# A change to a kernel

A Trainium2 kernel in raw Bass. Each change is traced through the code before it is run; then its result is given, and at the end why.

## The inputs

From the reference program:

~~~python
kernel_name = 'mk_seq_postln_d2_jaxref_r8_4fcd9f'
~~~

The reference program's inputs, by name, type and shape:

~~~text
L0_attn_x: float32 [4, 512, 128]
L0_attn_W_qkv: float32 [384, 128]
L0_attn_W_out: float32 [128, 128]
L0_ffn_shared_w1: float32 [512, 128]
L0_ffn_shared_w2: float32 [128, 512]
L0_ffn_experts_w1: float32 [8, 512, 128]
L0_ffn_experts_w2: float32 [8, 128, 512]
L0_ffn_gate_w: float32 [8, 128]
L1_attn_norm_w: float32 [128]
L1_attn_W_in: float32 [128, 512]
L1_attn_conv_w: float32 [256, 1, 4]
L1_attn_W_x: float32 [256, 96]
L1_attn_W_dt: float32 [64, 256]
L1_attn_b_dt: float32 [256]
L1_attn_A_log: float32 [256, 16]
L1_attn_D_param: float32 [256]
L1_attn_W_out: float32 [256, 128]
L1_ffn_w_router: float32 [128, 8]
L1_ffn_w_gate: float32 [8, 128, 512]
L1_ffn_w_up: float32 [8, 128, 512]
L1_ffn_w_down: float32 [8, 512, 128]
L1_ffn_ws_gate: float32 [128, 512]
L1_ffn_ws_up: float32 [128, 512]
L1_ffn_ws_down: float32 [512, 128]
~~~

## The kernel

This version passes the check below. Parts that the changes do not touch are left out, as marked.

~~~python
import numpy as np
import concourse.bass as bass
from concourse import mybir
from contextlib import ExitStack, contextmanager
F32 = mybir.dt.float32
BF16 = mybir.dt.bfloat16
I32 = mybir.dt.int32
U32 = mybir.dt.uint32
ALU = mybir.AluOpType
ACT = mybir.ActivationFunctionType
AXX = mybir.AxisListType.X
ds = bass.ds
P = 128
D = 128
NB = 4
S = 512
QT = S // P
T = NB * S
NT = T // P
NE = 8
HID = 512
HB = HID // P
ROUTED = (2 * T + NE * (P - 1)) // P
SLOTS = NT + ROUTED
ROWS = SLOTS * P
EI = 256
EH = EI // P
NS = 16
KC = 4
DTR = 64
BC = 2 * NS
LN_EPS = 1e-5
RMS_EPS = 1e-6
SCALE = float(D) ** -0.5
NEVER = -3.0e38
class Steps:
    def __init__(self, eng, sem):
        self.eng, self.sem, self.n = eng, sem, 0
    def mark(self, ins):
        ins.then_inc(self.sem, 1)
        self.n = self.n + 1
    def link(self, ins):
        self.mark(ins)
        self.eng.wait_ge(self.sem, self.n)
    @contextmanager
    def loop(self, lo, hi, per):
        base = self.n
        with self.eng.Fori(0, hi - lo) as i:
            self.n = base + i * per
            yield i + lo
        self.n = base + (hi - lo) * per
class Share:
    def __init__(self, sem, base):
        self.sem, self.base = sem, base
    def at(self, n):
        return self.sem, n + self.base
def build(nc, a, out):
    ctx = ExitStack()
    with ctx:
        def sb(name, shape, dt=F32):
            return ctx.enter_context(nc.sbuf_tensor(name, shape, dt))
        def sem(name):
            return ctx.enter_context(nc.semaphore(name))
        xs = nc.dram_tensor("xs", (ROWS, D), F32).ap()
        ys = nc.dram_tensor("ys", (ROWS, D), F32).ap()
        x_all = sb("x_all", [P, T])
        ident = sb("ident", [P, P])
        ones = sb("ones", [P, P])
        before = sb("before", [P, P])
# ... lines 70 to 99 left out
        logits = sb("logits", [P, NT, NE])
        rank8 = sb("rank8", [P, NE]); rank8i = sb("rank8i", [P, NE], I32)
        slot_row = sb("slot_row", [P, ROUTED]); slot_rowi = sb("slot_rowi", [P, ROUTED], I32)
        eq = sb("eq", [P, NT, NE]); sc = sb("sc", [P, NT, NE]); l2 = sb("l2", [P, NT, NE])
        oh = [sb(f"oh{k}", [P, NT, NE]) for k in range(2)]
        mm = [sb(f"mm{k}", [P, NT]) for k in range(2)]
        ms = [sb(f"ms{k}", [P, NT]) for k in range(2)]
        mask = sb("mask", [P, NT, NE])
        gap = sb("gap", [P, NT]); egap = sb("egap", [P, NT]); den = sb("den", [P, NT]); zsum = sb("zsum", [P, NT])
        gates = [sb(f"gates{k}", [P, NT]) for k in range(2)]
        carry = sb("carry", [P, NE, NT])
        tot = sb("tot", [P, NE, NT]); incl = sb("incl", [P, NE, NT])
        cnt_i = sb("cnt_i", [P, NE], I32); cnt = sb("cnt", [P, NE]); ends = sb("ends", [P, NE]); offs = sb("offs", [P, NE])
        pos = sb("pos", [P, NT, NE]); posk = sb("posk", [P, NT, NE]); posf = [sb(f"posf{k}", [P, NT]) for k in range(2)]
        rows = [sb(f"rows{k}", [P, NT], U32) for k in range(2)]
        past = sb("past", [P, ROUTED, NE]); slot_ef = sb("slot_ef", [P, ROUTED])
        slot_e = sb("slot_e", [P, SLOTS], I32)
# ... lines 117 to 122 left out
        def area(at, *shape):
            n = int(np.prod(shape))
            v = work[:, at:at + n]
            if len(shape) == 2:
                v = v.rearrange("p (a b) -> p a b", a=shape[0])
            return v
# ... lines 129 to 154 left out
        ps = ctx.enter_context(nc.psum_tensor("ps", [P, 8, 512], F32))
        def bank(k, n=512):
            return ps[:, k, 0:n]
        def tile_of(ap, t):
            return ap[:, ds(t * D, D)]
        def tiles(ap):
            return ap.rearrange("p (q d) -> p q d", d=D)
        def layers(name, per_layer):
            s = sem(name)
            return [Share(s, l * per_layer) for l in range(2)]
        def fills(k):
            return (SLOTS - k + 3) // 4
# ... lines 167 to 175 left out
        stats_set = layers("stats_set", NB); rstd_set = layers("rstd_set", NB)
        normed_set = layers("normed_set", NB); kept = layers("kept", NB)
        xs_stored = layers("xs_stored", 16 * NB)
        nT_ps = layers("nT_ps", NB); nT_set = layers("nT_set", NB)
        logit_ps = layers("logit_ps", NB); logits_set = layers("logits_set", NB)
        mask_set = layers("mask_set", 1); count_ps = layers("count_ps", 1)
        gap_set = layers("gap_set", 1); egap_set = layers("egap_set", 1)
        rows_set = layers("rows_set", 1); scattered = layers("scattered", 16 * 2 * NT)
        xin_loaded_ = [layers(f"xin_loaded{k}", 16 * fills(k)) for k in range(4)]
        xin_loaded = [[r[l] for r in xin_loaded_] for l in range(2)]
        x_ps = layers("x_ps", SLOTS); xT_set = layers("xT_set", SLOTS)
        h_ps = layers("h_ps", SLOTS); th_set = layers("th_set", SLOTS)
        hs_set = layers("hs_set", SLOTS); hT_ps = layers("hT_ps", SLOTS)
        hT_set = layers("hT_set", SLOTS); y_ps = layers("y_ps", SLOTS)
# ... lines 190 to 203 left out
        parts_set = sem("parts_set"); dl_ps = sem("dl_ps"); soft_abs = sem("soft_abs"); soft_exp = sem("soft_exp")
        soft_ln = sem("soft_ln"); soft_fix = sem("soft_fix"); du_set = sem("du_set"); delta_set = sem("delta_set")
        b_ps = sem("b_ps"); c_ps = sem("c_ps"); dA_set = sem("dA_set"); cc_set = sem("cc_set")
        dbu_set = sem("dbu_set"); st_set = sem("st_set"); hc_set = sem("hc_set"); y_sum = sem("y_sum")
        yg_set = sem("yg_set"); o_ps = sem("o_ps"); o_added = sem("o_added")
        block = ctx.enter_context(nc.Block())
        LOOP_LO, LOOP_TRIPS = 1, (SLOTS - 3) // 4
        def slot_steps(loop, step):
            for i in range(-2, LOOP_LO):
                step(0, i)
            with loop as m:
                for k in range(4):
                    step(m, LOOP_LO + k)
            for i in range(LOOP_LO + 4 * LOOP_TRIPS, SLOTS + 1):
                step(0, i)
        def valid(i, n=SLOTS):
            return not isinstance(i, int) or 0 <= i < n
        def wait_pos(eng, s, value):
            if isinstance(value, int) and value <= 0:
                return
            eng.wait_ge(*s.at(value))
        @block.sync
        def _(sp):
            def load_seq(b):
                if not isinstance(b, int):
                    sp.wait_ge(xbT_ps, b)
                sp.dma_start(xb, a["x"][ds(b * S, S), :].rearrange("(q p) d -> p q d", p=P)).then_inc(xb_loaded, 16)
            def load_weights(done, *pairs):
                for dst, name in pairs:
                    sp.dma_start(dst[:], a[name]).then_inc(done, 16)
            load_seq(0)
            load_weights(ld_att, (wq, "wq"), (wk, "wk"), (wv, "wv"), (woT, "woT"))
            load_weights(ld_gate, (gate[0], "gate0"), (gate[1], "gate1"))
            sp.dma_start(x_all[:].rearrange("p (t d) -> p t d", d=D),
                         a["x"].rearrange("(t p) d -> p t d", p=P)).then_inc(ld_x, 16)
            with sp.Fori(1, NB) as b:
                load_seq(b)
            load_weights(ld_ss, (norm_w, "norm_w"), (w_in, "w_in"), (conv, "conv"), (w_dtl, "w_dtl"), (w_bc3, "w_bc3"),
                         (w_dt, "w_dt"), (b_dt, "b_dt"), (a_log, "a_log"), (d_par, "d_par"), (w_out, "w_out"))
            def moe(l):
                with sp.Fori(0, NB) as b:
                    sp.wait_ge(*normed_set[l].at(b + 1))
                    sp.dma_start(xs[ds(b * S, S), :].rearrange("(q p) d -> p q d", p=P),
                                 normed[:, :, :]).then_inc(xs_stored[l].sem, 16)
                sp.wait_ge(*xs_stored[l].at(16 * NB))
                def load(i, k):
                    if not isinstance(i, int) or i >= 4:
                        sp.wait_ge(*x_ps[l].at(i - 3))
                    sp.dma_start(xin[k % 4][:, :], xs[ds(i * P, P), :]).then_inc(xin_loaded[l][k % 4].sem, 16)
                for i in range(4):
                    load(i, i)
                with sp.Fori(0, (NT - 4) // 4) as m:
                    for k in range(4):
                        load(m * 4 + (k + 4), k)
                sp.wait_ge(*scattered[l].at(16 * 2 * NT))
                trips = ROUTED // 4
                with sp.Fori(0, trips) as m:
                    for k in range(4):
                        load(m * 4 + (NT + k), k)
                for i in range(NT + 4 * trips, SLOTS):
                    load(i, i)
                if l == 0:
                    load_weights(ld_f1, (wg, "wg"), (wu, "wu"), (wd, "wd"))
                for k in range(4):
                    sp.wait_ge(*ys_stored[l][k].at(16 * fills(k)))
                sp.dma_start(tiles(shared), ys[0:T, :].rearrange("(t p) d -> p t d", p=P)).then_inc(shared_loaded[l].sem, 16)
            moe(0)
            moe(1)
            with sp.Fori(0, NB) as b:
                sp.wait_ge(*layer_out[1].at(b + 1))
                sp.dma_start(out[ds(b * S, S), :].rearrange("(q p) d -> p q d", p=P),
                             tiles(x_all[:, ds(b * S, S)])).then_inc(out_stored, 16)
            sp.wait_ge(out_stored, 16 * NB)
        @block.tensor
        def _(pe):
            mm_ = nc.tensor.matmul
            tr = nc.tensor.transpose
            pe.wait_ge(ld_att, 64)
            mm_(bank(5, P), wq[:, :], wk[:, :], start=True, stop=True).then_inc(w_ps, 1)
            mm_(bank(6, P), wv[:, :], woT[:, :], start=True, stop=True).then_inc(w_ps, 1)
            pe.wait_ge(consts, 4)
            pe.wait_ge(w_set, 2)
            def project(b):
                pe.wait_ge(xb_loaded, b * 16 + 16)
                for q in range(QT):
                    last = tr(ps[:, 6, q * P:(q + 1) * P], xb[:, q, :], ident[:, :])
                last.then_inc(xbT_ps, 1)
                pe.wait_ge(xbT_set, b + 1)
                mm_(bank(5), wqk[:, :], xbT, start=True, stop=True).then_inc(qm_ps, 1)
                for q in range(QT):
                    last = mm_(ps[:, 6, q * P:(q + 1) * P], xbT[:, q * P:(q + 1) * P], wvo[:, :], start=True, stop=True)
                last.then_inc(v_ps, 1)
            def router(l, b):
                pe.wait_ge(*normed_set[l].at(b + 1))
                for q in range(QT):
                    last = tr(ps[:, 5, q * P:(q + 1) * P], normed[:, q, :], ident[:, :])
                last.then_inc(nT_ps[l].sem, 1)
                pe.wait_ge(*nT_set[l].at(b + 1))
                for q in range(QT):
                    last = mm_(ps[:, 6, q * NE:(q + 1) * NE], normT[:, q * P:(q + 1) * P], gate[l][:, :],
                               start=True, stop=True)
                last.then_inc(logit_ps[l].sem, 1)
                pe.wait_ge(*logits_set[l].at(b + 1))
            def attend(b, first, final):
                pe.wait_ge(qmT_set, b + 1)
                for q in range(QT):
                    mm_(bank(q), qmT[:, q * P:(q + 1) * P], xbT, start=True, stop=True).then_inc(scores_ps, 1)
                pe.wait_ge(v_set, b + 1)
                if not final:
                    project(b + 1)
                def turn(q):
                    pe.wait_ge(probs_set, b * QT + (q + 1))
                    if q > 0 or not first:
                        pe.wait_ge(pT_set, b * QT + q)
                    for k in range(QT):
                        last = tr(ps[:, 7, k * P:(k + 1) * P], probs[:, q, k * P:(k + 1) * P], ident[:, :])
                    last.then_inc(pT_ps, 1)
                def context(q):
                    pe.wait_ge(pT_set, b * QT + (q + 1))
                    if q == 0 and not first:
                        pe.wait_ge(ctx_added, b)
                    for k in range(QT):
                        last = mm_(ps[:, 4, q * P:(q + 1) * P], pT[q % 2][:, k * P:(k + 1) * P],
                                   tile_of(v_all, b * QT + k), start=(k == 0), stop=(k == QT - 1))
                    last.then_inc(ctx_ps, 1)
                turn(0)
                for q in range(QT):
                    if q + 1 < QT:
                        turn(q + 1)
                    context(q)
                if not first:
                    router(0, b - 1)
            project(0)
            attend(0, True, False)
            pe.wait_ge(ld_gate, 32)
            with pe.Fori(1, NB - 1) as b:
                attend(b, False, False)
            attend(NB - 1, False, True)
            router(0, NB - 1)
            def moe(l):
                pe.wait_ge(*mask_set[l].at(1))
                flat = mask[:, :, :].rearrange("p t e -> p (t e)")
                mm_(bank(2, NT * NE), before[:, :], flat, start=True, stop=True)
                mm_(bank(3, NT * NE), ones[:, :], flat, start=True, stop=True).then_inc(count_ps[l].sem, 1)
                pe.wait_ge(*rows_set[l].at(1))
                wa, wb, wc = ((w1, None, w2), (wg, wu, wd))[l]
                hbank = (4, 6)
                pe.wait_ge(*((ld_f0, 32), (ld_f1, 48))[l])
                expert = {}
                def expert_of(i, k):
                    if isinstance(i, int):
                        expert.clear()
                        if i < NT:
                            return NE * HID
                        return pe.value_load(slot_e[0:1, i:i + 1], min_val=0, max_val=NE * HID)
                    if k not in expert:
                        expert[k] = pe.value_load(slot_e[0:1, ds(i, 1)], min_val=0, max_val=NE * HID)
                    return expert[k]
                def step(m, k):
                    i = m * 4 + k
                    x, h, t, y = i + 2, i + 1, i, i - 1
                    if valid(x):
                        q = (k + 2) % 4
                        pe.wait_ge(*xin_loaded[l][q].at((m + (k + 2) // 4 + 1) * 16))
                        wait_pos(pe, xT_set[l], x)
                        tr(bank(0, P), xin[q][:, :], ident[:, :]).then_inc(x_ps[l].sem, 1)
                    if valid(h):
                        p = (k + 1) % 2
                        e = expert_of(h, k + 1)
                        pe.wait_ge(*xT_set[l].at(h + 1))
                        wait_pos(pe, hs_set[l], h - 1)
                        last = mm_(bank(hbank[0] + p), xT[p][:, :], wa[:, ds(e, HID)], start=True, stop=True)
                        if wb is not None:
                            last = mm_(bank(hbank[1] + p), xT[p][:, :], wb[:, ds(e, HID)], start=True, stop=True)
                        last.then_inc(h_ps[l].sem, 1)
                        if not isinstance(h, int) and k < 3:
                            expert_of(h + 1, k + 2)
                    if valid(t):
                        p = k % 2
                        pe.wait_ge(*hs_set[l].at(t + 1))
                        wait_pos(pe, hT_set[l], t - 1)
                        for j in range(HB):
                            last = tr(ps[:, 2 + p, j * P:(j + 1) * P], hs[p][:, j * P:(j + 1) * P], ident[:, :])
                        last.then_inc(hT_ps[l].sem, 1)
                    if valid(y):
                        p = (k - 1) % 2
                        e = expert_of(y, k - 1)
                        pe.wait_ge(*hT_set[l].at(y + 1))
                        wait_pos(pe, yout_set[l], y)
                        for j in range(HB):
                            last = mm_(bank(1, D), hT[p][:, j * P:(j + 1) * P], wc[:, ds(e + j * D, D)],
                                       start=(j == 0), stop=(j == HB - 1))
                        last.then_inc(y_ps[l].sem, 1)
                slot_steps(pe.Fori(0, LOOP_TRIPS), step)
# ... lines 398 to 401 left out
            def ss(b, first):
# ... lines 403 to 407 left out
                for h in range(EH):
                    mm_(bank(1 + h), w_in[:, h * P:(h + 1) * P], xnT, start=True, stop=True).then_inc(xi_ps, 1)
                for h in range(EH):
                    mm_(bank(3 + h), w_in[:, EI + h * P:EI + (h + 1) * P], xnT, start=True, stop=True).then_inc(z_ps, 1)
                for h in range(EH):
                    pe.wait_ge(xi_set, b * EH + (h + 1))
# ... lines 414 to 430 left out
                def spread(n, j, p, free):
                    if free:
                        pe.wait_ge(dbu_set, n - 1)
                    mm_(bank(p), sel[:, ds(j * P, P)], parts[:, :], start=True, stop=True).then_inc(b_ps, 1)
                    if free:
                        pe.wait_ge(cc_set, n - 1)
                    mm_(bank(2 + p), sel[:, ds((j + NS) * P, P)], parts[:, :], start=True, stop=True).then_inc(c_ps, 1)
                def add_up(n, p, start, stop):
                    pe.wait_ge(hc_set, n + 1)
                    for h in range(EH):
                        last = mm_(bank(6 + h), ident[:, :], hc[p][:, h, :], start=start, stop=stop)
                    last.then_inc(y_sum, 1)
                def pair(m, spreads, adds, start, stop):
                    for p in range(2):
                        if spreads:
                            spread(b * NS + m * 2 + p, m * 2 + p, p, not (first and isinstance(m, int) and m == 0))
                    for p in range(2):
                        if adds:
                            add_up(b * NS + m * 2 + (p - 2), p, start and p == 0, stop and p == 1)
# ... lines 450 to 467 left out
        def _(act):
            A = nc.scalar.activation
            steps = Steps(act, act_step)
            def cp(dst, src, **kw):
                return A(dst, src, ACT.Copy, **kw)
            act.wait_ge(w_ps, 1)
# ... lines 474 to 476 left out
            def project(b):
                act.wait_ge(xbT_ps, b + 1)
                cp(xbT, bank(6)).then_inc(xbT_set, 1)
            def values(b):
                act.wait_ge(v_ps, b + 1)
                cp(v_all[:, ds(b * S, S)], bank(6)).then_inc(v_set, 1)
            def router(l, b):
                act.wait_ge(*nT_ps[l].at(b + 1))
                cp(normT[:, :], bank(5)).then_inc(nT_set[l].sem, 1)
            def attend(b, first, final):
                def soften(q):
                    act.wait_ge(nmax_set, b * QT + (q + 1))
                    A(probs[:, q, :], bank(q), ACT.Exp, bias=nmx[:, q:q + 1], scale=SCALE,
                      accum_out=rs[:, q:q + 1]).then_inc(probs_set, 1)
                for q in range(QT - 1):
                    soften(q)
                if not final:
                    project(b + 1)
                soften(QT - 1)
                if not final:
                    values(b + 1)
                for q in range(QT):
                    act.wait_ge(pT_ps, b * QT + (q + 1))
                    cp(pT[q % 2], bank(7)).then_inc(pT_set, 1)
                if not first:
                    router(0, b - 1)
# ... lines 503 to 506 left out
            with act.Fori(1, NB - 1) as b:
                attend(b, False, False)
            act.dma_start(w2[:], a["w2"]).then_inc(ld_f0, 16)
            attend(NB - 1, False, True)
            router(0, NB - 1)
            def moe(l):
                act.wait_ge(*gap_set[l].at(1))
                A(egap[:, :], gap[:, :], ACT.Exp).then_inc(egap_set[l].sem, 1)
                if l:
                    act.wait_ge(*gap_set[l].at(2))
                    A(sc[:, :, :], l2[:, :, :], ACT.Exp).then_inc(egap_set[l].sem, 1)
                def step(m, k):
                    i = m * 4 + k
                    h, t, y = i + 1, i, i - 1
                    if valid(h):
                        p = (k + 1) % 2
                        act.wait_ge(*h_ps[l].at(h + 1))
                        wait_pos(act, hs_set[l], h - 1)
                        A(th[p], bank(4 + p), ACT.Tanh, scale=0.5).then_inc(th_set[l].sem, 1)
                    if valid(t):
                        p = k % 2
                        act.wait_ge(*hT_ps[l].at(t + 1))
                        wait_pos(act, y_ps[l], t - 1)
                        cp(hT[p], bank(2 + p)).then_inc(hT_set[l].sem, 1)
                    if valid(y):
                        q = (k - 1) % 4
                        act.wait_ge(*y_ps[l].at(y + 1))
                        wait_pos(act, ys_stored[l][q], (m + (k - 1) // 4) * 16)
                        A(yout[q][:, :], bank(1, D), ACT.Copy, scale=0.5).then_inc(yout_set[l].sem, 1)
                        act.wait_ge(*yout_set[l].at(y + 1))
                        act.dma_start(ys[ds(y * P, P), :], yout[q][:, :]).then_inc(ys_stored[l][q].sem, 16)
                slot_steps(act.Fori(0, LOOP_TRIPS), step)
                with act.Fori(0, NB) as b:
                    act.wait_ge(*var_set[l].at(b + 1))
                    A(srt, mv[:, :, 1], ACT.Sqrt).then_inc(std_set[l].sem, 1)
            moe(0)
            act.wait_ge(ld_ss, 160)
            A(a_neg[:, :], a_log[:, :], ACT.Exp).then_inc(a_set, 1)
            def ss(b):
                act.wait_ge(*layer_out[0].at(NB))
# ... lines 547 to 562 left out
                act.wait_ge(bc_ps, b + 1)
                cp(hi[:, :], ps[0:3 * BC, 5, :]).then_inc(hi_set, 1)
                act.wait_ge(dtl_ps, b + 1)
                cp(dts[0:DTR, :], ps[0:DTR, 0, :]).then_inc(dts_set, 1)
                act.wait_ge(dl_ps, b + 1)
                act.wait_ge(xa_set, b * EH + EH)
# ... lines 569 to 574 left out
                act.wait_ge(act_step, steps.n)
                A(u2, u1, ACT.Exp, scale=-1.0).then_inc(soft_exp, 1)
                act.wait_ge(soft_exp, b + 1)
                A(u1, u2, ACT.Ln, bias=1.0).then_inc(soft_ln, 1)
                act.wait_ge(delta_set, b + 1)
                def state(n, j, p, fresh):
                    if not fresh:
                        act.wait_ge(st_set, n - 1)
                    for h in range(EH):
                        lo = 1 if h else 0
                        last = A(dA[p][:, h, lo:S], delta[:, h, lo:S], ACT.Exp, scale=a_neg[:, ds(j + h * NS, 1)])
                    last.then_inc(dA_set, 1)
                    act.wait_ge(c_ps, n + 1)
                    if not fresh:
                        act.wait_ge(hc_set, n - 1)
                    cp(cc[p], bank(2 + p)).then_inc(cc_set, 1)
# ... lines 591 to 602 left out
        def _(dve):
            V = nc.vector
            steps = Steps(dve, dve_step)
            link = steps.link
            def take_qm(b):
                dve.wait_ge(qm_ps, b + 1)
                V.tensor_copy(qmT, bank(5)).then_inc(qmT_set, 1)
            def take_logits(l, b):
                dve.wait_ge(*logit_ps[l].at(b + 1))
                V.tensor_copy(logits[:].rearrange("p t e -> p (t e)")[:, ds(b * QT * NE, QT * NE)],
                              ps[:, 6, 0:QT * NE]).then_inc(logits_set[l].sem, 1)
            def norm_stats(done):
                for q in range(QT):
                    steps.mark(V.bn_stats(stats[:, q, :], pre[:, q, :]))
                dve.wait_ge(dve_step, steps.n)
                V.tensor_copy(stats_n[:, :], stats[:, :, 0])
                for q in range(QT - 1):
                    V.bn_aggr(mv[:, q, :], stats[:, q, :])
                done(V.bn_aggr(mv[:, QT - 1, :], stats[:, QT - 1, :]))
            NORM_STEPS = QT
            COMBINE_STEPS = 3 * QT - 1 + NORM_STEPS + 2
            def norm_apply(l, b):
                dve.wait_ge(*rstd_set[l].at(b + 1))
                for q in range(QT):
                    last = V.tensor_scalar(normed[:, q, :], pre[:, q, :], mv[:, q, 0:1], rstd[:, q:q + 1],
                                           ALU.subtract, ALU.mult)
                last.then_inc(normed_set[l].sem, 1)
            def reuse(l, b):
                dve.wait_ge(*xs_stored[l].at(b * 16 + 16))
                dve.wait_ge(*kept[l].at(b + 1))
            def attend_norm(b):
                dve.wait_ge(ctx_ps, b * QT + QT)
                for q in range(QT):
                    last = V.scalar_tensor_tensor(out=pre[:, q, :], in0=ps[:, 4, q * P:(q + 1) * P],
                                                  scalar=rinv[:, q:q + 1], in1=tile_of(x_all, b * QT + q),
                                                  op0=ALU.mult, op1=ALU.add)
                last.then_inc(ctx_added, 1)
                dve.wait_ge(ctx_added, b + 1)
                norm_stats(lambda ins: ins.then_inc(stats_set[0].sem, 1))
                norm_apply(0, b)
            ATT_NORM = NORM_STEPS
            def attend(b, first, final):
                for q in range(QT):
                    dve.wait_ge(scores_ps, b * QT + (q + 1))
                    link(V.reduce_max(mx[:, q:q + 1], bank(q), AXX))
                    V.tensor_scalar(nmx[:, q:q + 1], mx[:, q:q + 1], -SCALE, None, ALU.mult).then_inc(nmax_set, 1)
                if not final:
                    take_qm(b + 1)
                if not first:
                    attend_norm(b - 1)
                    take_logits(0, b - 1)
                    reuse(0, b - 1)
                dve.wait_ge(probs_set, b * QT + QT)
                link(V.reciprocal(rinv, rs))
# ... lines 657 to 671 left out
            def moe(l):
                tok_exp = [P, NT, NE]
                def over_e(ap):
                    return ap.unsqueeze(2).to_broadcast(tok_exp)
                def over_t(ap):
                    return ap.unsqueeze(1).to_broadcast(tok_exp)
                dve.wait_ge(*logits_set[l].at(NB))
                src = logits
                for k in range(2):
                    link(V.reduce_max(mm[k][:, :], src[:, :, :], AXX))
                    link(V.tensor_tensor(eq[:, :, :], src[:, :, :], over_e(mm[k][:, :]), ALU.is_equal))
                    link(V.tensor_tensor(sc[:, :, :], eq[:, :, :], over_t(rank8[:, :]), ALU.mult))
                    link(V.reduce_max(ms[k][:, :], sc[:, :, :], AXX))
                    link(V.tensor_tensor(oh[k][:, :, :], sc[:, :, :], over_e(ms[k][:, :]), ALU.is_equal))
                    if k == 0:
                        link(V.scalar_tensor_tensor(out=l2[:, :, :].rearrange("p t e -> p (t e)"),
                                                    in0=oh[0][:, :, :].rearrange("p t e -> p (t e)"), scalar=NEVER,
                                                    in1=logits[:, :, :].rearrange("p t e -> p (t e)"),
                                                    op0=ALU.mult, op1=ALU.add))
                        src = l2
                V.tensor_tensor(mask[:, :, :], oh[0][:, :, :], oh[1][:, :, :], ALU.add).then_inc(mask_set[l].sem, 1)
                V.tensor_tensor(gap[:, :], mm[1][:, :], mm[0][:, :], ALU.subtract).then_inc(gap_set[l].sem, 1)
                if l:
                    V.tensor_tensor(l2[:, :, :], logits[:, :, :], over_e(mm[0][:, :]), ALU.subtract).then_inc(gap_set[l].sem, 1)
                dve.wait_ge(*count_ps[l].at(1))
                link(V.tensor_copy(tot[:, :, :], ps[:, 3, 0:NT * NE].rearrange("p (t e) -> p e t", e=NE)))
                flat = "p e t -> p (e t)"
                link(V.tensor_tensor_scan(incl[:, :, :].rearrange(flat), carry[:, :, :].rearrange(flat),
                                          tot[:, :, :].rearrange(flat), 0.0, ALU.mult, ALU.add))
                link(V.tensor_scalar(cnt_i[:, :], incl[:, :, NT - 1], float(P - 1), None, ALU.add))
                link(V.tensor_scalar(cnt_i[:, :], cnt_i[:, :], 7, None, ALU.arith_shift_right))
                link(V.tensor_scalar(cnt[:, :], cnt_i[:, :], float(P), None, ALU.mult))
                link(V.tensor_tensor_scan(ends[:, :], ones[:, 0:NE], cnt[:, :], float(T), ALU.mult, ALU.add))
                link(V.tensor_tensor(offs[:, :], ends[:, :], cnt[:, :], ALU.subtract))
                link(V.tensor_tensor(incl[:, :, :], incl[:, :, :], tot[:, :, :], ALU.subtract))
                link(V.tensor_tensor(pos[:, :, :], incl[:, :, :].rearrange("p e t -> p t e"),
                                     ps[:, 2, 0:NT * NE].rearrange("p (t e) -> p t e", e=NE), ALU.add))
                link(V.tensor_tensor(pos[:, :, :], pos[:, :, :], over_t(offs[:, :]), ALU.add))
                for k in range(2):
                    link(V.tensor_tensor(posk[:, :, :], pos[:, :, :], oh[k][:, :, :], ALU.mult))
                    link(V.reduce_sum(posf[k][:, :], posk[:, :, :], AXX))
                    link(V.tensor_copy(rows[k][:, :], posf[k][:, :]))
                shp = [P, ROUTED, NE]
                link(V.tensor_tensor(past[:, :, :], slot_row[:, :].unsqueeze(2).to_broadcast(shp),
                                     ends[:, :].unsqueeze(1).to_broadcast(shp), ALU.is_ge))
                link(V.reduce_sum(slot_ef[:, :], past[:, :, :], AXX))
                V.tensor_scalar(slot_e[:, NT:SLOTS], slot_ef[:, :], float(NE - 1), float(HID), ALU.min, ALU.mult).then_inc(rows_set[l].sem, 1)
                dve.wait_ge(*egap_set[l].at(1))
                if l:
                    dve.wait_ge(*egap_set[l].at(2))
                    link(V.reduce_sum(zsum[:, :], sc[:, :, :], AXX))
                    link(V.tensor_scalar(zsum[:, :], zsum[:, :], 1e-8, 1.0, ALU.mult, ALU.add))
                    link(V.tensor_tensor(den[:, :], zsum[:, :], egap[:, :], ALU.add))
                else:
                    link(V.tensor_scalar(den[:, :], egap[:, :], 1.0, None, ALU.add))
                link(V.reciprocal(gates[0][:, :], den[:, :]))
                link(V.tensor_tensor(gates[1][:, :], gates[0][:, :], egap[:, :], ALU.mult))
                def step(m, k):
                    i = m * 4 + k
                    x, h = i + 2, i + 1
                    if valid(x):
                        p = k % 2
                        dve.wait_ge(*x_ps[l].at(x + 1))
                        wait_pos(dve, h_ps[l], x - 1)
                        V.tensor_copy(xT[p][:, :], bank(0, P)).then_inc(xT_set[l].sem, 1)
                    if valid(h):
                        p = (k + 1) % 2
                        dve.wait_ge(*th_set[l].at(h + 1))
                        wait_pos(dve, hT_ps[l], h - 1)
                        if l:
                            link(V.scalar_tensor_tensor(out=ga[p], in0=th[p], scalar=1.0, in1=bank(4 + p),
                                                        op0=ALU.add, op1=ALU.mult))
                            V.tensor_tensor(hs[p], ga[p], bank(6 + p), ALU.mult).then_inc(hs_set[l].sem, 1)
                        else:
                            V.scalar_tensor_tensor(out=hs[p], in0=th[p], scalar=1.0, in1=bank(4 + p),
                                                   op0=ALU.add, op1=ALU.mult).then_inc(hs_set[l].sem, 1)
                slot_steps(steps.loop(0, LOOP_TRIPS, 4 * l), step)
                dve.wait_ge(*shared_loaded[l].at(16))
                with steps.loop(0, NB // 2, 2 * COMBINE_STEPS) as m:
                    for g in range(2):
# ... lines 752 to 765 left out
                        norm_stats(link)
                        V.tensor_scalar(mv[:, :, 1], mv[:, :, 1], LN_EPS, None, ALU.add).then_inc(var_set[l].sem, 1)
                        dve.wait_ge(*std_set[l].at(b + 1))
                        link(V.reciprocal(rstd[:, :], srt))
# ... lines 770 to 781 left out
            def ss(b, first):
# ... lines 783 to 786 left out
                for h in range(EH):
                    dve.wait_ge(z_th, b * EH + (h + 1))
                    V.scalar_tensor_tensor(out=zs[:, h, :], in0=u2[:, h, :], scalar=1.0, in1=bank(3 + h),
                                           op0=ALU.add, op1=ALU.mult).then_inc(zs_set, 1)
                for h in range(EH):
                    dve.wait_ge(conv_th, b * EH + (h + 1))
                    V.scalar_tensor_tensor(out=xa[:, h, :], in0=u1[:, h, :], scalar=1.0, in1=bank(1 + h),
                                           op0=ALU.add, op1=ALU.mult).then_inc(xa_set, 1)
                dve.wait_ge(hi_set, b + 1)
                r = res[0:3 * BC, :]
# ... lines 797 to 842 left out
            SS_STEPS = 4 + 1 + 1 + EH + NORM_STEPS
# ... lines 844 to 848 left out
        def _(pool):
            G = nc.gpsimd
# ... lines 851 to 872 left out
            def diagonals():
                pool.wait_ge(ld_ss, 160)
                link(G.tensor_scalar(conv[:, :, :], conv[:, :, :], 0.5, None, ALU.mult))
                for h in range(EH):
                    for k in range(KC):
                        G.tensor_scalar(diag[:, h * KC + k, :], ident[:, :], conv[:, h, k:k + 1], None, ALU.mult)\
                            .then_inc(diag_set, 1)
            def norm(l):
                def one(b):
                    if l:
                        ss(b)
                    pool.wait_ge(*stats_set[l].at(b + 1))
                    link(G.tensor_tensor(mv[:, :, 1], mv[:, :, 1], eps[:, 0, :], ALU.add))
                    G.tensor_tensor(rstd[:, :], mv[:, :, 1], half[:, :], ALU.pow).then_inc(rstd_set[l].sem, 1)
                    pool.wait_ge(*normed_set[l].at(b + 1))
                    G.tensor_copy(x_all[:, ds(b * S, S)], normed[:].rearrange("p q d -> p (q d)")).then_inc(kept[l].sem, 1)
# ... lines 889 to 903 left out
                def weigh(n, p, fresh):
                    pool.wait_ge(st_set, n + 1)
                    pool.wait_ge(cc_set, n + 1)
                    if not fresh:
                        pool.wait_ge(y_sum, n - 1)
                    G.tensor_tensor(hc[p], st[p],
                                    cc[p].unsqueeze(1).to_broadcast([P, EH, S]), ALU.mult).then_inc(hc_set, 1)
# ... lines 911 to 915 left out
            def moe(l):
                pool.wait_ge(*rows_set[l].at(1))
                pool.wait_ge(*kept[l].at(NB))
                pool.wait_ge(xs_zeroed, 16)
                for t in range(NT):
                    for k in range(2):
                        G.indirect_dma_start(out=xs, out_offset=bass.IndirectOffsetOnAxis(ap=rows[k][:, t:t + 1], axis=0),
                                             in_=x_all[:, t * D:(t + 1) * D], in_offset=None).then_inc(scattered[l].sem, 16)
                if l == 0:
                    diagonals()
                for k in range(4):
                    pool.wait_ge(*ys_stored[l][k].at(16 * fills(k)))
                for t in range(NT):
                    if t >= 8:
                        pool.wait_ge(*combined[l].at(t // 4 - 1))
                    for k in range(2):
                        G.indirect_dma_start(out=y_k[k][t % 8], out_offset=None, in_=ys,
                                             in_offset=bass.IndirectOffsetOnAxis(ap=rows[k][:, t:t + 1], axis=0))\
                            .then_inc(gathered[l][t % 8].sem, 16)
# ... lines 935 to 938 left out
def kernel(**inputs):
# ... lines 940 to 970 left out
    args = {k: nc.dram_tensor(f"in_{k}", v.shape, mybir.dt.from_np(v.dtype), kind="ExternalInput").ap()
            for k, v in put.items()}
    out = nc.dram_tensor("out", (T, D), F32, kind="ExternalOutput").ap()
# ... lines 974 to 977 left out
~~~

## The check

Each version is built for the chip and then run in the instruction-level simulator with its race detector on. The run must end, and the outputs must be finite and agree with the reference within bounds. A version can fail by a data race, a semaphore race, a deadlock, NaN or inf, wrong values, a read of memory that it has not written, or a refusal by the build. The simulator fills memory that was never written with NaN and refuses most reads of bytes that still belong to an earlier tile. The race detector takes semaphore waits and drains, with what follows from them, as order. Queue order serves between TensorE's matmuls and transposes, except in the row-tile case below; on another engine it does not order a compute instruction's write after an earlier compute instruction's read, whatever the distance. It also counts as data races, when nothing orders them, two engines on one PSUM bank and 32-partition quadrant, reads included; two matmuls from different row tiles of one tiling mode into one bank and quadrant; and two Pool instructions in which different Q7 cores both read or both write the same 16 partitions, the cores being counted from each operand's start partition. A wait on an engine's compute instruction covers its earlier compute instructions. Most reads of SBUF or PSUM bytes last written under another tensor's name are refused, padding included.

## Change 1, to the kernel above

~~~diff
--- before.py
+++ after.py
@@ -179,8 +179,9 @@
         nT_ps = layers("nT_ps", NB); nT_set = layers("nT_set", NB)
         logit_ps = layers("logit_ps", NB); logits_set = layers("logits_set", NB)
         mask_set = layers("mask_set", 1); count_ps = layers("count_ps", 1)
+        counts_taken = layers("counts_taken", 1)
         gap_set = layers("gap_set", 1); egap_set = layers("egap_set", 1)
-        rows_set = layers("rows_set", 1); scattered = layers("scattered", 16 * 2 * NT)
+        rows_set = layers("rows_set", 2); scattered = layers("scattered", 16 * 2 * NT)
         xin_loaded_ = [layers(f"xin_loaded{k}", 16 * fills(k)) for k in range(4)]
         xin_loaded = [[r[l] for r in xin_loaded_] for l in range(2)]
         x_ps = layers("x_ps", SLOTS); xT_set = layers("xT_set", SLOTS)
@@ -207,7 +208,9 @@
         dbu_set = sem("dbu_set"); st_set = sem("st_set"); hc_set = sem("hc_set"); y_sum = sem("y_sum")
         yg_set = sem("yg_set"); o_ps = sem("o_ps"); o_added = sem("o_added")
         block = ctx.enter_context(nc.Block())
-        LOOP_LO, LOOP_TRIPS = 1, (SLOTS - 3) // 4
+        LOOP_LO = 9
+        LOOP_TRIPS = (SLOTS - 2 - LOOP_LO) // 4
+        COUNT_STEP, EGAP_STEP = 1, 2
         def slot_steps(loop, step):
             for i in range(-2, LOOP_LO):
                 step(0, i)
@@ -216,6 +219,7 @@
                     step(m, LOOP_LO + k)
             for i in range(LOOP_LO + 4 * LOOP_TRIPS, SLOTS + 1):
                 step(0, i)
+        before_ps, tiles_ps = (ps[:, 0, P + k * NT * NE:P + (k + 1) * NT * NE] for k in range(2))
         def valid(i, n=SLOTS):
             return not isinstance(i, int) or 0 <= i < n
         def wait_pos(eng, s, value):
@@ -241,17 +245,21 @@
             load_weights(ld_ss, (norm_w, "norm_w"), (w_in, "w_in"), (conv, "conv"), (w_dtl, "w_dtl"), (w_bc3, "w_bc3"),
                          (w_dt, "w_dt"), (b_dt, "b_dt"), (a_log, "a_log"), (d_par, "d_par"), (w_out, "w_out"))
             def moe(l):
-                with sp.Fori(0, NB) as b:
+                def keep_rows(b):
                     sp.wait_ge(*normed_set[l].at(b + 1))
                     sp.dma_start(xs[ds(b * S, S), :].rearrange("(q p) d -> p q d", p=P),
                                  normed[:, :, :]).then_inc(xs_stored[l].sem, 16)
-                sp.wait_ge(*xs_stored[l].at(16 * NB))
                 def load(i, k):
                     if not isinstance(i, int) or i >= 4:
                         sp.wait_ge(*x_ps[l].at(i - 3))
                     sp.dma_start(xin[k % 4][:, :], xs[ds(i * P, P), :]).then_inc(xin_loaded[l][k % 4].sem, 16)
+                with sp.Fori(0, NB - 1) as b:
+                    keep_rows(b)
+                sp.wait_ge(*xs_stored[l].at(16 * (NB - 1)))
                 for i in range(4):
                     load(i, i)
+                keep_rows(NB - 1)
+                sp.wait_ge(*xs_stored[l].at(16 * NB))
                 with sp.Fori(0, (NT - 4) // 4) as m:
                     for k in range(4):
                         load(m * 4 + (k + 4), k)
@@ -341,14 +349,16 @@
             attend(NB - 1, False, True)
             router(0, NB - 1)
             def moe(l):
-                pe.wait_ge(*mask_set[l].at(1))
-                flat = mask[:, :, :].rearrange("p t e -> p (t e)")
-                mm_(bank(2, NT * NE), before[:, :], flat, start=True, stop=True)
-                mm_(bank(3, NT * NE), ones[:, :], flat, start=True, stop=True).then_inc(count_ps[l].sem, 1)
-                pe.wait_ge(*rows_set[l].at(1))
                 wa, wb, wc = ((w1, None, w2), (wg, wu, wd))[l]
                 hbank = (4, 6)
                 pe.wait_ge(*((ld_f0, 32), (ld_f1, 48))[l])
+                def counts():
+                    pe.wait_ge(*mask_set[l].at(1))
+                    pe.wait_ge(*xT_set[l].at(COUNT_STEP + 2))
+                    flat = mask[:, :, :].rearrange("p t e -> p (t e)")
+                    mm_(before_ps, before[:, :], flat, start=True, stop=True)
+                    mm_(tiles_ps, ones[:, :], flat, start=True, stop=True).then_inc(count_ps[l].sem, 1)
+                    pe.wait_ge(*counts_taken[l].at(1))
                 expert = {}
                 def expert_of(i, k):
                     if isinstance(i, int):
@@ -362,6 +372,10 @@
                 def step(m, k):
                     i = m * 4 + k
                     x, h, t, y = i + 2, i + 1, i, i - 1
+                    if isinstance(m, int) and i == COUNT_STEP:
+                        counts()
+                    if isinstance(m, int) and i == LOOP_LO - 1:
+                        pe.wait_ge(*rows_set[l].at(2))
                     if valid(x):
                         q = (k + 2) % 4
                         pe.wait_ge(*xin_loaded[l][q].at((m + (k + 2) // 4 + 1) * 16))
@@ -376,7 +390,7 @@
                         if wb is not None:
                             last = mm_(bank(hbank[1] + p), xT[p][:, :], wb[:, ds(e, HID)], start=True, stop=True)
                         last.then_inc(h_ps[l].sem, 1)
-                        if not isinstance(h, int) and k < 3:
+                        if not isinstance(h, int) and k < LOOP_LO + 3:
                             expert_of(h + 1, k + 2)
                     if valid(t):
                         p = k % 2
@@ -510,14 +524,17 @@
             attend(NB - 1, False, True)
             router(0, NB - 1)
             def moe(l):
-                act.wait_ge(*gap_set[l].at(1))
-                A(egap[:, :], gap[:, :], ACT.Exp).then_inc(egap_set[l].sem, 1)
-                if l:
-                    act.wait_ge(*gap_set[l].at(2))
-                    A(sc[:, :, :], l2[:, :, :], ACT.Exp).then_inc(egap_set[l].sem, 1)
+                def exp_gaps():
+                    act.wait_ge(*gap_set[l].at(1))
+                    A(egap[:, :], gap[:, :], ACT.Exp).then_inc(egap_set[l].sem, 1)
+                    if l:
+                        act.wait_ge(*gap_set[l].at(2))
+                        A(sc[:, :, :], l2[:, :, :], ACT.Exp).then_inc(egap_set[l].sem, 1)
                 def step(m, k):
                     i = m * 4 + k
                     h, t, y = i + 1, i, i - 1
+                    if isinstance(m, int) and i == EGAP_STEP:
+                        exp_gaps()
                     if valid(h):
                         p = (k + 1) % 2
                         act.wait_ge(*h_ps[l].at(h + 1))
@@ -675,60 +692,79 @@
                     return ap.unsqueeze(2).to_broadcast(tok_exp)
                 def over_t(ap):
                     return ap.unsqueeze(1).to_broadcast(tok_exp)
-                dve.wait_ge(*logits_set[l].at(NB))
-                src = logits
-                for k in range(2):
-                    link(V.reduce_max(mm[k][:, :], src[:, :, :], AXX))
-                    link(V.tensor_tensor(eq[:, :, :], src[:, :, :], over_e(mm[k][:, :]), ALU.is_equal))
-                    link(V.tensor_tensor(sc[:, :, :], eq[:, :, :], over_t(rank8[:, :]), ALU.mult))
-                    link(V.reduce_max(ms[k][:, :], sc[:, :, :], AXX))
-                    link(V.tensor_tensor(oh[k][:, :, :], sc[:, :, :], over_e(ms[k][:, :]), ALU.is_equal))
-                    if k == 0:
-                        link(V.scalar_tensor_tensor(out=l2[:, :, :].rearrange("p t e -> p (t e)"),
-                                                    in0=oh[0][:, :, :].rearrange("p t e -> p (t e)"), scalar=NEVER,
-                                                    in1=logits[:, :, :].rearrange("p t e -> p (t e)"),
-                                                    op0=ALU.mult, op1=ALU.add))
-                        src = l2
-                V.tensor_tensor(mask[:, :, :], oh[0][:, :, :], oh[1][:, :, :], ALU.add).then_inc(mask_set[l].sem, 1)
-                V.tensor_tensor(gap[:, :], mm[1][:, :], mm[0][:, :], ALU.subtract).then_inc(gap_set[l].sem, 1)
-                if l:
-                    V.tensor_tensor(l2[:, :, :], logits[:, :, :], over_e(mm[0][:, :]), ALU.subtract).then_inc(gap_set[l].sem, 1)
-                dve.wait_ge(*count_ps[l].at(1))
-                link(V.tensor_copy(tot[:, :, :], ps[:, 3, 0:NT * NE].rearrange("p (t e) -> p e t", e=NE)))
-                flat = "p e t -> p (e t)"
-                link(V.tensor_tensor_scan(incl[:, :, :].rearrange(flat), carry[:, :, :].rearrange(flat),
-                                          tot[:, :, :].rearrange(flat), 0.0, ALU.mult, ALU.add))
-                link(V.tensor_scalar(cnt_i[:, :], incl[:, :, NT - 1], float(P - 1), None, ALU.add))
-                link(V.tensor_scalar(cnt_i[:, :], cnt_i[:, :], 7, None, ALU.arith_shift_right))
-                link(V.tensor_scalar(cnt[:, :], cnt_i[:, :], float(P), None, ALU.mult))
-                link(V.tensor_tensor_scan(ends[:, :], ones[:, 0:NE], cnt[:, :], float(T), ALU.mult, ALU.add))
-                link(V.tensor_tensor(offs[:, :], ends[:, :], cnt[:, :], ALU.subtract))
-                link(V.tensor_tensor(incl[:, :, :], incl[:, :, :], tot[:, :, :], ALU.subtract))
-                link(V.tensor_tensor(pos[:, :, :], incl[:, :, :].rearrange("p e t -> p t e"),
-                                     ps[:, 2, 0:NT * NE].rearrange("p (t e) -> p t e", e=NE), ALU.add))
-                link(V.tensor_tensor(pos[:, :, :], pos[:, :, :], over_t(offs[:, :]), ALU.add))
-                for k in range(2):
-                    link(V.tensor_tensor(posk[:, :, :], pos[:, :, :], oh[k][:, :, :], ALU.mult))
-                    link(V.reduce_sum(posf[k][:, :], posk[:, :, :], AXX))
-                    link(V.tensor_copy(rows[k][:, :], posf[k][:, :]))
-                shp = [P, ROUTED, NE]
-                link(V.tensor_tensor(past[:, :, :], slot_row[:, :].unsqueeze(2).to_broadcast(shp),
-                                     ends[:, :].unsqueeze(1).to_broadcast(shp), ALU.is_ge))
-                link(V.reduce_sum(slot_ef[:, :], past[:, :, :], AXX))
-                V.tensor_scalar(slot_e[:, NT:SLOTS], slot_ef[:, :], float(NE - 1), float(HID), ALU.min, ALU.mult).then_inc(rows_set[l].sem, 1)
-                dve.wait_ge(*egap_set[l].at(1))
-                if l:
-                    dve.wait_ge(*egap_set[l].at(2))
-                    link(V.reduce_sum(zsum[:, :], sc[:, :, :], AXX))
-                    link(V.tensor_scalar(zsum[:, :], zsum[:, :], 1e-8, 1.0, ALU.mult, ALU.add))
-                    link(V.tensor_tensor(den[:, :], zsum[:, :], egap[:, :], ALU.add))
-                else:
-                    link(V.tensor_scalar(den[:, :], egap[:, :], 1.0, None, ALU.add))
-                link(V.reciprocal(gates[0][:, :], den[:, :]))
-                link(V.tensor_tensor(gates[1][:, :], gates[0][:, :], egap[:, :], ALU.mult))
+                def routing():
+                    dve.wait_ge(*logits_set[l].at(NB))
+                    src = logits
+                    for k in range(2):
+                        link(V.reduce_max(mm[k][:, :], src[:, :, :], AXX))
+                        link(V.tensor_tensor(eq[:, :, :], src[:, :, :], over_e(mm[k][:, :]), ALU.is_equal))
+                        link(V.tensor_tensor(sc[:, :, :], eq[:, :, :], over_t(rank8[:, :]), ALU.mult))
+                        link(V.reduce_max(ms[k][:, :], sc[:, :, :], AXX))
+                        link(V.tensor_tensor(oh[k][:, :, :], sc[:, :, :], over_e(ms[k][:, :]), ALU.is_equal))
+                        if k == 0:
+                            link(V.scalar_tensor_tensor(out=l2[:, :, :].rearrange("p t e -> p (t e)"),
+                                                        in0=oh[0][:, :, :].rearrange("p t e -> p (t e)"), scalar=NEVER,
+                                                        in1=logits[:, :, :].rearrange("p t e -> p (t e)"),
+                                                        op0=ALU.mult, op1=ALU.add))
+                            src = l2
+                        yield
+                    V.tensor_tensor(mask[:, :, :], oh[0][:, :, :], oh[1][:, :, :], ALU.add).then_inc(mask_set[l].sem, 1)
+                    V.tensor_tensor(gap[:, :], mm[1][:, :], mm[0][:, :], ALU.subtract).then_inc(gap_set[l].sem, 1)
+                    if l:
+                        V.tensor_tensor(l2[:, :, :], logits[:, :, :], over_e(mm[0][:, :]),
+                                        ALU.subtract).then_inc(gap_set[l].sem, 1)
+                    yield
+                    dve.wait_ge(*count_ps[l].at(1))
+                    link(V.tensor_copy(tot[:, :, :], tiles_ps.rearrange("p (t e) -> p e t", e=NE)))
+                    V.tensor_copy(pos[:, :, :].rearrange("p t e -> p (t e)"), before_ps).then_inc(counts_taken[l].sem, 1)
+                    yield
+                    dve.wait_ge(*counts_taken[l].at(1))
+                    flat = "p e t -> p (e t)"
+                    link(V.tensor_tensor_scan(incl[:, :, :].rearrange(flat), carry[:, :, :].rearrange(flat),
+                                              tot[:, :, :].rearrange(flat), 0.0, ALU.mult, ALU.add))
+                    link(V.tensor_scalar(cnt_i[:, :], incl[:, :, NT - 1], float(P - 1), None, ALU.add))
+                    link(V.tensor_scalar(cnt_i[:, :], cnt_i[:, :], 7, None, ALU.arith_shift_right))
+                    yield
+                    link(V.tensor_scalar(cnt[:, :], cnt_i[:, :], float(P), None, ALU.mult))
+                    link(V.tensor_tensor_scan(ends[:, :], ones[:, 0:NE], cnt[:, :], float(T), ALU.mult, ALU.add))
+                    link(V.tensor_tensor(offs[:, :], ends[:, :], cnt[:, :], ALU.subtract))
+                    link(V.tensor_tensor(incl[:, :, :], incl[:, :, :], tot[:, :, :], ALU.subtract))
+                    link(V.tensor_tensor(pos[:, :, :], incl[:, :, :].rearrange("p e t -> p t e"),
+                                         pos[:, :, :], ALU.add))
+                    yield
+                    link(V.tensor_tensor(pos[:, :, :], pos[:, :, :], over_t(offs[:, :]), ALU.add))
+                    for k in range(2):
+                        link(V.tensor_tensor(posk[:, :, :], pos[:, :, :], oh[k][:, :, :], ALU.mult))
+                        link(V.reduce_sum(posf[k][:, :], posk[:, :, :], AXX))
+                        last = V.tensor_copy(rows[k][:, :], posf[k][:, :])
+                        if k == 0:
+                            link(last)
+                    last.then_inc(rows_set[l].sem, 1)
+                    yield
+                    shp = [P, ROUTED, NE]
+                    link(V.tensor_tensor(past[:, :, :], slot_row[:, :].unsqueeze(2).to_broadcast(shp),
+                                         ends[:, :].unsqueeze(1).to_broadcast(shp), ALU.is_ge))
+                    link(V.reduce_sum(slot_ef[:, :], past[:, :, :], AXX))
+                    V.tensor_scalar(slot_e[:, NT:SLOTS], slot_ef[:, :], float(NE - 1), float(HID),
+                                    ALU.min, ALU.mult).then_inc(rows_set[l].sem, 1)
+                    yield
+                    dve.wait_ge(*egap_set[l].at(1))
+                    if l:
+                        dve.wait_ge(*egap_set[l].at(2))
+                        link(V.reduce_sum(zsum[:, :], sc[:, :, :], AXX))
+                        link(V.tensor_scalar(zsum[:, :], zsum[:, :], 1e-8, 1.0, ALU.mult, ALU.add))
+                        link(V.tensor_tensor(den[:, :], zsum[:, :], egap[:, :], ALU.add))
+                    else:
+                        link(V.tensor_scalar(den[:, :], egap[:, :], 1.0, None, ALU.add))
+                    link(V.reciprocal(gates[0][:, :], den[:, :]))
+                    link(V.tensor_tensor(gates[1][:, :], gates[0][:, :], egap[:, :], ALU.mult))
+                    yield
+                route = routing()
                 def step(m, k):
                     i = m * 4 + k
                     x, h = i + 2, i + 1
+                    if isinstance(m, int):
+                        next(route, None)
                     if valid(x):
                         p = k % 2
                         dve.wait_ge(*x_ps[l].at(x + 1))
~~~

### Trace

1. The diff in order.
- Semaphores: new `counts_taken`; `rows_set` goes to 2 counts per layer.
- `LOOP_LO` 1→9, new trip formula, `COUNT_STEP`=1, `EGAP_STEP`=2.
- `before_ps`, `tiles_ps`: columns of PSUM bank 0, replacing banks 2 and 3.
- SP: slots 0–3 load after three of the four `xs` stores.
- PE: counting moves to step 1, the `rows_set` wait to step 8; prefetch bound becomes `k < LOOP_LO + 3`.
- ACT: gap exponentials move to step 2.
- DVE: routing becomes a generator advanced by each static step.

2. Constants: T=2048, NT=16, ROUTED=5112//128=39, SLOTS=55. The old loop had 52//4=13 trips over i=1..52. The new one has (55-2-9)//4=11 trips over i=9..52. Both leave the tail 53..55. The prologue is i=-2..8, eleven steps.

3. Does the generator finish before the loop is emitted? It has nine yields: two top-k, mask, counts, cnt_i, offsets, rows, `slot_e`, gates. They run at i=-2,-1,0,1,2,3,4,5,6, and the call at i=7 ends it. `next(route, None)` tolerates further calls, including the tail. Every routing link is static and precedes `steps.loop`, whose body still holds one link per step when l=1, so `4 * l` stands.

4. Index checks at k=9..12. PE's `xin` wait at k=9 is x=11+4m, q=3, count m+2+1, which is x//4+1. ACT's `ys_stored` wait at k=9 is y=8+4m, count m+2. In the prologue, i=8 gives x=10, 48, for slots 2, 6, 10. At the tail, i=53 gives y=52, 13*16. Parities use k, and 4m is even. These agree.

5. Does the prefetch read a bad slot? At k=9,10,11 it loads keys 11,12,13; at m=10, k=11 the slot is 53, below 55. The loop body loads keys 8..13, six values, as the old body loaded 0..5. Slots below NT read in the loop are columns 10..15 of `slot_e`; their fill is in omitted lines, but the old loop read columns from 0 upward, so no new column is read. PE waits `rows_set` at(2) at step 8, before the first register load; static h≤9 and y≤7 return `NE * HID`.

6. Bank 0. At PE step 1, x=0,1,2 have been transposed. `counts()` waits `xT_set` at 3, so DVE has finished all three reads of bank 0. Columns 128:256 and 256:384 fit the 512. The second `start=True` clears flags over the bank but, by the Trainium skill's PSUM page, not data, so the first product survives. DVE copies both out and increments `counts_taken` on the second copy; PE waits for it before transposing x=3 into bank 0. No two engines overlap there.

7. Can that handshake deadlock? DVE step 0 emits mask, then needs x_ps 3 and th_set 2. PE step 0 issues x=2 (xT_set 2, from DVE step -1), h=1, and t=0 (hs_set 1, from DVE step -1). ACT step 0 gives th 2 without waiting for gaps. Thus DVE reaches step 1 and waits `count_ps`; PE has mask_set 1 and xT_set 3 available. ACT step 2's gap exponentials need only the `gap_set` increments from DVE step 0. DVE step 6 needs egap from ACT step 2. PE step 8 needs DVE step 5, whose earlier copies reach x=6, which PE issued at step 4. SP reaches slots up to 15 before its `scattered` wait, and Pool scatters after DVE step 4. No cycle.

8. Pool still waits `rows_set` at(1). `rows[0]` is linked and the first increment sits on the `rows[1]` copy, so both exist; Pool does not read `slot_e`. For l=1 the base is 2, giving 3 and 4. Both increments are DVE's, in order. `counts_taken` is 1 then 2.

9. Routing data across the cuts. `mm`, `oh`, `l2` are linked before each yield. `pos` is unlinked but its counter is awaited by DVE before the next segment. In-place `pos` add reads and writes the same element. For l=1, ACT writes `sc` after DVE's linked reads and waits at(2) for the new `l2`. The expert copies, tanh products and transposes between segments touch `xT`, `ga`, `hs`, not the named routing tensors.

10. PE lost the wait on `rows_set` before slot work; what else did that protect? PE's `router` ends on `logits_set`, and awaited `nT_set` before. For l=0 the last router is `router(0, NB - 1)`, so DVE's reads of banks 0–6 and ACT's reads of banks 0–3, 5–7 are covered before the first slot write. For l=1 the last lines of the PE state phase are omitted; if `router(1, ·)` ends it, the same waits hold. ACT's `th` write follows `h_ps`, hence that PE point and the first DVE copy.

11. Early loads. Rows 0–511 are from store b=0; SP waits 48, meaning all three outstanding stores finished, the full count the DMA page asks for. The fourth store is issued only later, to rows 1536–2047, disjoint from the loads. `xs_stored` at 64 then precedes loads from slot 4. DVE's `reuse` waits remain satisfiable, since SP waits for nothing new before the fourth store.

12. Do those loads overwrite something live while block 3 still runs? For l=1 the old PE reads of `xin` are long finished, as SP has waited on all `ys_stored` at the end of layer 0. For l=0, the allocation of `xin` is omitted. Its uses are `xin[q][:, :]`, in the style of the separately named tensors rather than bare views such as `th[p]`; the lines shown give no overlap with attention buffers. This stays unverified.

13. Slots 0–3 may now be loaded while store b=3 still reads `normed`. No slot instruction shown writes `normed`, and Pool's `kept` copy only reads it. Scatters still wait for `kept` NB.

14. Legality: the new PSUM copies are fp32 on VectorE with one PSUM input; N=128 matmuls stay in one bank. The one added semaphore cannot be totalled from the lines shown.

15. No fault follows from the printed code. The riskiest new access is the pair of count matmuls into bank 0, closed by `pe.wait_ge(*xT_set[l].at(COUNT_STEP + 2))` and `pe.wait_ge(*counts_taken[l].at(1))`. The residual risk is the unseen placement of `xin`, which would show as a data race. The forecast is a pass.

Verdict before the run: it passes the check (chance of passing: 83 in 100).

### Result

The version passed the check.

## Why change 1 passed

A near version failed with a data race:

~~~text
RaceCondition: Single-core race (core 0)
WRITE(xs) without proper synchronization with prior op WRITE(xs) that updates scattered to 544, but this WRITE only waited on scattered >= 512. Both are SDMA packets (numbered per (queue, engine) ring, over the whole run, in the order their producers registered them): prior is packet #66 on SWDGE queue 0 (qPoolDynamic) engine 10; current is packet #93 on SWDGE queue 0 (qPoolDynamic) engine 0: different SDMA engines of one queue, and nothing but a waited semaphore orders packets across engines. Remedy: wait the earlier DMA's semaphore before issuing the later one, or keep every packet of one de [cut]
[cut]
~~~

From that version to this one:

~~~diff
--- before.py
+++ after.py
@@ -182,5 +182,5 @@
         counts_taken = layers("counts_taken", 1)
         gap_set = layers("gap_set", 1); egap_set = layers("egap_set", 1)
-        rows_set = layers("rows_set", 1); scattered = layers("scattered", 16 * 2 * NT)
+        rows_set = layers("rows_set", 2); scattered = layers("scattered", 16 * 2 * NT)
         xin_loaded_ = [layers(f"xin_loaded{k}", 16 * fills(k)) for k in range(4)]
         xin_loaded = [[r[l] for r in xin_loaded_] for l in range(2)]
~~~

`rows_set` now receives two DVE increments per layer: one on the `rows[1]` copy, one on the `slot_e` write. `layers` gives layer l the base `l * per_layer`, so `layers("rows_set", 2)` makes layer 1 wait for 3 (Pool, `at(1)`) and 4 (PE, `at(2)`), which only layer 1's own increments reach.

The near version differs only in `layers("rows_set", 1)`. There Pool's layer 1 wait is for 2, already met by layer 0's second increment, and PE's is for 3, met by layer 1's `rows` before its `slot_e`. Each layer issues 2 × 16 scatters at 16, so 512 is layer 0's total and 544 is layer 1's second scatter. The message pairs that with a write to `xs` that waited only for 512, likely a later layer 1 scatter. Pool could then read `rows` partly from layer 0 and partly rewritten, so two scatters can name one `xs` row; this is likely, since the message does not show the indices.

The deciding rule is in the code (base arithmetic). The message and the DMA page agree that only a waited semaphore orders packets across engines. In the passing version, scatters in flight need no mutual wait while all indices come from one routing and differ.

The moved count matmuls are held by `pe.wait_ge(*xT_set[l].at(COUNT_STEP + 2))` and the `counts_taken` wait.

On a chip. No chip run of this version is shown, and a pass in the simulator leaves that open.

The trace in hindsight. Step 8 decided the near version's fault: "For l=1 the base is 2, giving 3 and 4". It did not follow what a base of 1 would allow, and step 15 ranked the bank 0 matmuls as riskier.

Step 5 is false in "columns 10..15": the first y in the loop is slot 8, through key 8, so the columns are 8..15. The close survives, because the old loop read from column 0.

Step 9 is false in "`mm`, `oh`, `l2` are linked before each yield": layer 1's second write of `l2` has only `then_inc(gap_set[l].sem, 1)`; ACT's `at(2)` orders it, as the step later says.

Step 11 is false in "SP waits for nothing new before the fourth store": the added `sp.wait_ge(*xs_stored[l].at(16 * (NB - 1)))` stands before `keep_rows(NB - 1)`. The close survives, because that wait is only for SP's own three earlier stores.

Steps 10 and 12 rested on left-out lines (layer 1's last router, the place of `xin`), and step 12 partly on naming style. The pass settles both doubts for the simulator.

To carry over. When a change adds an increment to a semaphore shared by layers through a per-layer base, recount the increments per layer against that base and recompute every later layer's wait value.
